# A change to a kernel

A Trainium2 kernel in raw Bass. Each change is traced through the code before it is run; then its result is given, and at the end why.

## The inputs

From the reference program:

~~~python
kernel_name = 'mk_flamingo_gated_d1_seqx_r4_05d586'
~~~

The reference program's inputs, by name, type and shape:

~~~text
x: float32 [16, 128, 256]
ctx_1024: float32 [16, 128, 256]
fside_BxS2_0: float32 [16, 128]
itok_BxS2_0_7: int32 [16, 128]
mask_BxS2_bf0: bool [16, 128]
g_xattn: float32 [1]
g_ffn: float32 [1]
L0_xattn_Wq: float32 [256, 256]
L0_xattn_Wk_b: float32 [8, 256, 256]
L0_xattn_Wv_b: float32 [8, 256, 256]
L0_xattn_Wo: float32 [256, 256]
L0_xattn_bo: float32 [256]
L0_ffn_w_router: float32 [256]
L0_ffn_W_qkv: float32 [768, 256]
L0_ffn_W_out: float32 [256, 256]
L0_ffn_g1: float32 [256]
L0_ffn_g2: float32 [256]
L0_ffn_W1: float32 [682, 256]
L0_ffn_W2: float32 [682, 256]
L0_ffn_W3: float32 [256, 682]
~~~

## The kernel

This version passes the check below. Parts that the changes do not touch are left out, as marked.

~~~python
import numpy as np
import concourse.bass as bass
from concourse import mybir
from contextlib import ExitStack
F32 = mybir.dt.float32
BF16 = mybir.dt.bfloat16
I32 = mybir.dt.int32
U32 = mybir.dt.uint32
U8 = mybir.dt.uint8
ALU = mybir.AluOpType
ACT = mybir.ActivationFunctionType
AX = mybir.AxisListType
P = 128
B = 16
D = 256
KC = D // P
H = 16
HD = D // H
G = 4
C = H // G
SLOT = P // G
E = 8
NTILE = B + E
DFF = 682
FC = 6
DFFP = FC * P
# ... lines 27 to 30 left out
NS = 2
NB = B // NS
UN = 4
TILE_BITS = P.bit_length() - 1
def at_least(eng, sem, n):
    if not (isinstance(n, int) and n == 0):
        eng.wait_ge(sem, n)
def turns(eng, n, body):
    body(0)
    with eng.Fori(1, n) as i:
        body(i)
def build(nc, x, ctx_in, times, times_t, bucket_t, pad, pad_t, g_x, g_f, wq, wkv, wo, bo,
          w_router, wqkv_t, wout_t, g1, g2, w1t, w2t, w3t, out):
    stack = ExitStack()
    with stack:
        def sb(name, shape, dt=F32):
            return stack.enter_context(nc.sbuf_tensor(name, shape, dt))
        def pair(name, shape, dt=F32):
            return [sb(f"{name}{s}", shape, dt) for s in range(NS)]
        def sem(name):
            return stack.enter_context(nc.semaphore(name))
        def sems(name, n=NS):
            return [sem(f"{name}{s}") for s in range(n)]
# ... lines 54 to 60 left out
        neg_half = sb("neg_half", [P, 2])
# ... lines 62 to 74 left out
        wo_pad = sb("wo_pad", [P, C, D])
# ... lines 76 to 79 left out
        wout_pad = sb("wout_pad", [P, C, D])
        w1_pad = sb("w1_pad", [P, KC, DFFP])
        w2_pad = sb("w2_pad", [P, KC, DFFP])
        w3_pad = sb("w3_pad", [P, FC, D])
# ... lines 84 to 107 left out
        expert_f = sb("expert_f", [1, NTILE])
        expert_i = sb("expert_i", [1, NTILE], I32)
        slot_lo_u = sb("slot_lo_u", [P, B], U32)
        slot_hi_u = sb("slot_hi_u", [P, B], U32)
        slot_lo = sb("slot_lo", [P, B])
        slot_hi = sb("slot_hi", [P, B])
        table_cols = sb("table_cols", [P, NTILE], U32)
        tile_index = sb("tile_index", [P, UN], U32)
# ... lines 116 to 121 stand in the diff
        x_bias = pair("x_bias", [P, D])
        stats = pair("stats", [P, 6])
        mean_var = pair("mean_var", [P, 2])
        pow_in = pair("pow_in", [P, 2])
        pow_out = pair("pow_out", [P, 2])
        any_open = pair("any_open", [P, 1])
        q_rstd = pair("q_rstd", [P, 1])
        neg_l = pair("neg_l", [P, P], BF16)
        neg_t = pair("neg_t", [P, P], BF16)
# ... lines 131 to 134 left out
        q_t = pair("q_t", [P, C, P])
        k_t = pair("k_t", [P, C, P])
        q_aug = pair("q_aug", [P, C, P])
        max_pad = pair("max_pad", [P, C, G, SLOT])
        probs = pair("probs", [P, G, C, P])
# ... lines 140 to 142 left out
        attn_t = pair("attn_t", [P, C, P])
# ... lines 144 to 166 left out
        banks = [stack.enter_context(nc.psum_tensor(f"bank{i}", [P, 512], F32)) for i in range(8)]
        def bank(s, g):
            return banks[4 * s + g]
# ... lines 170 to 189 left out
        table_ready = sem("table_ready")
        index_ready = sem("index_ready")
        ctx_gathered = sems("ctx_gathered", UN)
        ctx_turned = sems("ctx_turned", UN)
        ctx_t_ready = sems("ctx_t_ready", UN)
        kv_in_psum = sems("kv_in_psum", UN)
        kv_copied = sems("kv_copied", UN)
        kv_stored = sems("kv_stored", UN)
# ... lines 198 to 203 stand in the diff
        x_bias_ready = sems("x_bias_ready")
        dve_step = sems("dve_step")
        pow_asked = sems("pow_asked")
        pow_ready = sems("pow_ready")
        masks_ready = sems("masks_ready")
        xn_ready = sems("xn_ready")
        xn_in_psum = sems("xn_in_psum")
        xn_t_ready = sems("xn_t_ready")
        q_in_psum = sems("q_in_psum")
        k_in_psum = sems("k_in_psum")
        v_in_psum = sems("v_in_psum")
        q_t_ready = sems("q_t_ready")
        k_t_ready = sems("k_t_ready")
# ... lines 217 to 222 left out
        pv_ready = sems("pv_ready")
# ... lines 224 to 235 left out
        ff_b_ready = sems("ff_b_ready")
# ... lines 237 to 245 left out
        def _(sp):
            sp.dma_start(bucket_i[:, :], bucket_t).then_inc(bucket_loaded, 16)
            sp.dma_start(wkv_sb[:, :, :, :].rearrange("p a e n -> p (a e n)"), wkv).then_inc(wkv_loaded, 16)
            def load_x(s, it):
                sp.dma_start(x_sb[s][:, :], x[bass.ds(NS * it + s, 1), :, :].rearrange("a p d -> (a p) d")
                             ).then_inc(x_loaded[s], 16)
# ... lines 252 to 262 left out
            sp.dma_start(w2_pad[:, :, 0:DFF], w2t.rearrange("(k p) n -> p k n", p=P)).then_inc(weights_loaded, 16)
# ... lines 264 to 266 left out
            sp.dma_start(w3_pad[:, 0:FC - 1, :], w3t[0:(FC - 1) * P, :].rearrange("(k p) n -> p k n", p=P)).then_inc(weights_loaded, 16)
            sp.wait_ge(dve_const, 1)
            for g in range(G):
                for dst, src in ((wo_pad, wo), (wout_pad, wout_t)):
                    sp.dma_start(dst[SLOT * g:SLOT * g + HD, :, :],
                                 src.rearrange("(c g j) n -> g j c n", c=C, g=G)[g]).then_inc(weights_loaded, 16)
            sp.dma_start(w3_pad[0:DFF - (FC - 1) * P, FC - 1, :], w3t[(FC - 1) * P:DFF, :]).then_inc(weights_loaded, 16)
            with sp.Fori(2, NTILE // UN) as i:
                store_tiles(i)
            def half(it, s, has_x, has_z, more):
                if has_z:
                    sp.wait_ge(out_ready[s], it)
                    sp.dma_start(out[bass.ds(NS * (it - 1) + s, 1), :, :].rearrange("a p d -> (a p) d"), y_out[s][:, :]
                                 ).then_inc(out_stored[s], 16)
                if has_x and more:
                    sp.wait_ge(x_bias_ready[s], it + 1)
                    sp.wait_ge(xn_ready[s], it + 1)
                    load_x(s, it + 1)
            def rows(it, first=False, last=False, more=True):
                for s in range(NS):
                    half(it, s, not last, not first, more)
            rows(0, first=True)
            with sp.Fori(1, NB - 1) as it:
                rows(it)
            rows(NB - 1, more=False)
            rows(NB, last=True)
            for s in range(NS):
                sp.wait_ge(out_stored[s], 16 * NB)
# ... lines 295 to 297 left out
        def _(pool):
# ... lines 299 to 303 left out
            pool.affine_select(out=before_b[:, :], in_=before_b[:, :], compare_op=ALU.is_gt, fill=0.0,
                               base=0, pattern=[[1, P]], channel_multiplier=-1)
            pool.affine_select(out=scan_keep[:, :, :], in_=scan_keep[:, :, :], compare_op=ALU.not_equal, fill=0.0,
                               base=0, pattern=[[0, E], [1, B]], channel_multiplier=0).then_inc(routing_consts, 1)
            pool.iota(token_ids_i[:, :], pattern=[[P, B]], base=0, channel_multiplier=1).then_inc(pool_const, 1)
            pool.iota(tile_marks[:, :], pattern=[[P, B]], base=0, channel_multiplier=0,
                      allow_small_or_imprecise_dtypes=True)
            pool.iota(tile_ids[:, :], pattern=[[1, NTILE]], base=0, channel_multiplier=0,
                      allow_small_or_imprecise_dtypes=True)
            pool.iota(places[:, :], pattern=[[1, P]], base=0, channel_multiplier=0,
# ... lines 314 to 320 left out
            pool.memset(neg_half[:, :], -0.5)
            pool.wait_ge(pool_const, 7)
            pool.affine_select(out=ident[:, :], in_=ident[:, :], compare_op=ALU.not_equal, fill=1.0,
                               base=0, pattern=[[-1, P]], channel_multiplier=1).then_inc(pool_const, 1)
            pool.affine_select(out=later_neg[:, :], in_=later_neg[:, :], compare_op=ALU.is_gt, fill=0.0,
                               base=0, pattern=[[1, P]], channel_multiplier=-1)
            pool.affine_select(out=earlier_neg[:, :], in_=earlier_neg[:, :], compare_op=ALU.is_gt, fill=0.0,
                               base=0, pattern=[[-1, P]], channel_multiplier=1)
            for g in range(G):
                ins = pool.affine_select(out=minus_one_rows[:, :], in_=minus_one_rows[:, :], compare_op=ALU.not_equal,
                                         fill=-1.0, base=-(SLOT * g + HD), pattern=[[0, 1]], channel_multiplier=1)
                ins.then_inc(pool_const, 1)
# ... lines 333 to 346 left out
            def hold():
                pool.wait_ge(table_ready, 1)
            def carry(n):
                at_least(pool, pool_carried, n)
                pool.tensor_tensor(pool_held[:, :], neg_half[0:1, 0:1], neg_half[0:1, 0:1], ALU.add).then_inc(pool_carried, 1)
            def gather_tiles(i):
                hold()
                for j in range(UN):
                    at_least(pool, ctx_gathered[j], 16 * i)
                pool.tensor_copy(tile_index[:, :], table_cols[:, bass.ds(UN * i, UN)]).then_inc(index_ready, 1)
                for j in range(UN):
                    pool.wait_ge(index_ready, i + 1)
                    at_least(pool, ctx_turned[j], i)
                    carry(UN * i + j)
                    pool.indirect_dma_start(out=tile_ctx[j][:, :], out_offset=None, in_=ctx_in,
                                            in_offset=bass.IndirectOffsetOnAxis(ap=tile_index[:, j:j + 1], axis=0)
                                            ).then_inc(ctx_gathered[j], 16)
            turns(pool, NTILE // UN, gather_tiles)
            def gather_kv(s, it):
                pool.tensor_copy(kv_index[s][:, :], slot_u[:, bass.ds(NS * it + s, 1)]).then_inc(kv_index_ready[s], 1)
                pool.wait_ge(kv_index_ready[s], it + 1)
                carry(NTILE + NS * it + s)
                pool.indirect_dma_start(out=kv_raw[s][:, :], out_offset=None, in_=kv_sorted,
# ... lines 370 to 375 stand in the diff
                                 ).then_inc(v1_ready[s], 1)
            def add_bias(s, it):
# ... lines 378 to 423 stand in the diff
            act.dma_start(gates_raw[:, 1:2], g_f.rearrange("(a n) -> a n", a=1).to_broadcast([P, 1])).then_inc(small_loaded, 16)
            act.dma_start(g1_col[:, :], g1).then_inc(small_loaded, 16)
            act.dma_start(g2_col[:, :], g2).then_inc(small_loaded, 16)
            act.dma_start(time_cols[:, :], times_t).then_inc(small_loaded, 16)
            act.dma_start(pad_cols[:, :], pad_t).then_inc(small_loaded, 16)
            act.dma_start(router_row[:, :], w_router.rearrange("(a n) -> a n", a=1).to_broadcast([P, D])).then_inc(small_loaded, 16)
            act.dma_start(bias_row[:, :], bo.rearrange("(a n) -> a n", a=1).to_broadcast([P, D])).then_inc(small_loaded, 16)
            act.wait_ge(small_loaded, 16 * 8)
# ... lines 432 to 436 left out
                                   ACT.Copy).then_inc(ctx_t_ready[j], 1)
            turns(act, NTILE // UN, copy_tiles)
            def three(t):
                return t.rearrange("p (k m) -> p k m", k=KC)
            def copy_xn(s, it):
                act.wait_ge(xn_in_psum[s], it + 1)
                act.activation(xn_t[s][:, :, :], three(bank(s, 0)[:, 0:D]), ACT.Copy).then_inc(xn_t_ready[s], 1)
            def copy_q(s, u):
# ... lines 445 to 453 stand in the diff
                act.activation(v2[s][:, :, 0:HD], bank(s, 3)[:, 0:D].rearrange("p (h d) -> p h d", h=H),
                               ACT.Copy).then_inc(v2_ready[s], 1)
            def exponentials(s, u):
                act.wait_ge(scores_t_ready[s], u + 1)
                for g in (3, 0, 1, 2):
                    act.activation(probs[s][:, g, :, :], bank(s, g)[:, :].rearrange("p (c m) -> p c m", c=C),
                                   ACT.Exp, scale=SCALE).then_inc(probs_ready[s], 1)
            def copy_h(s, it):
                act.wait_ge(h_in_psum[s], it + 1)
                act.activation(h_t[s][:, :, :], three(bank(s, 3)[:, 0:D]), ACT.Copy).then_inc(h_t_ready[s], 1)
            def copy_h2(s, it):
                act.wait_ge(h2_in_psum[s], it + 1)
                act.activation(h2_t[s][:, :, :], three(bank(s, 0)[:, 0:D]), ACT.Copy).then_inc(h2_t_ready[s], 1)
            def tanh_half(s, it):
                act.wait_ge(ff_a_ready[s], it + 1)
# ... lines 469 to 506 stand in the diff
            pe.wait_ge(onehot_ready, 1)
            pe.matmul(banks[6][:, 0:P], before_b[:, :], onehot_b[:, :, :], start=True, stop=True)
            pe.matmul(banks[7][:, 0:P], ones_b[:, :], onehot_b[:, :, :], start=True, stop=True).then_inc(counts_ready, 1)
            for b in range(B):
                if b % 4 == 0:
                    pe.wait_ge(places_ready, b // 4 + 1)
                ins = pe.matmul(banks[5][:, 0:NTILE], at_place[:, b, :], id_of_tile[:, b, :], start=(b == 0), stop=(b == B - 1))
            ins.then_inc(table_in_psum, 1)
            def turn(dst, src):
                for k in range(KC):
                    ins = pe.transpose(dst[:, k * P:(k + 1) * P], src[:, k * P:(k + 1) * P], ident[:, :])
                return ins
# ... lines 519 to 521 left out
            def project_tile(j, i):
                expert = nc.tensor.value_load(expert_i[0:1, bass.ds(UN * i + j, 1)], min_val=0, max_val=E - 1)
                pe.wait_ge(ctx_t_ready[j], i + 1)
                at_least(pe, kv_copied[j], i)
                for k in range(KC):
                    ins = pe.matmul(banks[2 + j][:, :], tile_ctx_t[j % 2][:, k, :],
                                    wkv_sb[:, k, bass.ds(expert, 1), :].rearrange("p a n -> p (a n)"),
                                    start=(k == 0), stop=(k == KC - 1))
                ins.then_inc(kv_in_psum[j], 1)
# ... lines 531 to 540 left out
                        turn_tile(j + 1, i)
                    project_tile(j, i)
            turns(pe, NTILE // UN, tiles)
            def turn_xn(s, it):
                pe.wait_ge(xn_ready[s], it + 1)
                turn(bank(s, 0), xn[s]).then_inc(xn_in_psum[s], 1)
            def project_pad(dst, w, act_t, chunks=range(C)):
                for c in chunks:
                    for k in range(KC):
# ... lines 550 to 559 stand in the diff
                pe.wait_ge(xn_t_ready[s], it + 1)
                ins = project_pad(bank(s, 1), wq_pad, xn_t[s], chunks)
                if chunks[-1] == C - 1:
                    ins.then_inc(q_in_psum[s], 1)
            def head(t, c, g):
                return t[SLOT * g:SLOT * g + SLOT, c, :]
            def add_mask(s, g, half, mask):
                pe.matmul(bank(s, g)[:, half * 2 * P:(half + 1) * 2 * P].rearrange("p (c m) -> p c m", c=2), ident_b[:, :],
                          mask[:, :].unsqueeze(1).to_broadcast([P, 2, P]), start=True, stop=False, skip_group_check=True)
            def products(s, c, a, b):
                for g in range(G):
                    ins = pe.matmul(bank(s, g)[:, c * P:(c + 1) * P], head(a[s], c, g), head(b[s], c, g),
                                    start=False, stop=True, skip_group_check=True)
                return ins
            def scores_first(s, u, z_count=0):
                pe.wait_ge(masks_ready[s], u + 1)
                pe.wait_ge(q_t_ready[s], u + 1)
                pe.wait_ge(k_t_ready[s], u + 1)
                for g in range(G):
                    if g == G - 1:
                        at_least(pe, x3_ready[s], z_count)
                    add_mask(s, g, 0, neg_l[s])
                for c in (0, 1):
                    products(s, c, q_t, k_t)
                for g in range(G):
                    add_mask(s, g, 1, neg_l[s])
            def scores_chunk(s, c):
                ins = products(s, c, q_t, k_t)
                if c == C - 1:
                    ins.then_inc(scores_ready[s], 1)
            def turn_max(s, u):
                pe.wait_ge(max_ready[s], u + 1)
                for c in range(C):
                    ins = pe.transpose(bank(s, 0)[:, c * P:(c + 1) * P],
                                       max_pad[s][:, c, :, :].rearrange("p g w -> p (g w)"), ident[:, :])
                ins.then_inc(max_in_psum[s], 1)
            def scores_turned_first(s, u):
                for g in (1, 2, 3, 0):
                    if g == 0:
                        pe.wait_ge(q_aug_ready[s], u + 1)
# ... lines 600 to 607 stand in the diff
                    ins.then_inc(scores_t_ready[s], 1)
            def weigh_values(s, u, v):
                pe.wait_ge(probs_ready[s], G * u + G)
                for c in range(C):
                    for g in range(G):
                        ins = pe.matmul(bank(s, 0)[SLOT * g:SLOT * g + SLOT, c * P:(c + 1) * P], v[s][:, G * c + g, :],
                                        probs[s][:, g, c, :], start=True, stop=True)
                ins.then_inc(pv_ready[s], 1)
            def mix_heads(s, u, w):
                pe.wait_ge(attn_t_ready[s], u + 1)
                for c in range(C):
                    ins = pe.matmul(bank(s, 2)[:, 0:D], attn_t[s][:, c, :], w[:, c, :], start=(c == 0), stop=(c == C - 1))
                ins.then_inc(mixed_ready[s], 1)
# ... lines 621 to 626 left out
            def q_and_k_layer2(s, it):
                pe.wait_ge(h_t_ready[s], it + 1)
                project_pad(bank(s, 1), wq2_pad, h_t[s]).then_inc(q_in_psum[s], 1)
                project_pad(bank(s, 2), wk2_pad, h_t[s]).then_inc(k_in_psum[s], 1)
            def v_layer2(s, it):
                for k in range(KC):
                    ins = pe.matmul(bank(s, 3)[:, 0:D], h_t[s][:, k, :], wv2[:, k, :], start=(k == 0), stop=(k == KC - 1))
                ins.then_inc(v_in_psum[s], 1)
# ... lines 635 to 637 left out
            def ff_place(s, n, first, second):
                return (bank(s, first)[:, n * P:(n + 1) * P] if n < 4 else bank(s, second)[:, (n - 4) * P:(n - 3) * P])
            def ff_up(s, w, first, second, chunks, done=None):
                for n in chunks:
                    for k in range(KC):
                        ins = pe.matmul(ff_place(s, n, first, second), w[:, k, n * P:(n + 1) * P], h2_t[s][:, k, :],
                                        start=(k == 0), stop=(k == KC - 1))
                if done is not None:
                    ins.then_inc(done[s], 1)
            def ff_down(s, it, bk, chunks, done=None):
                pe.wait_ge(hidden_ready[s], it + 1)
                for n in chunks:
                    ins = pe.matmul(bk[:, 0:D], hidden[s][:, n * P:(n + 1) * P], w3_pad[:, n, :],
                                    start=(n in (FF_FIRST[0], FF_REST[0])), stop=(n in (FF_FIRST[-1], FF_REST[-1])),
                                    skip_group_check=True)
                if done is not None:
                    ins.then_inc(done[s], 1)
# ... lines 655 to 679 stand in the diff
                if has_x and has_y:
                    q_layer1(s, it, (3,))
                if has_z:
                    ff_down(s, it - 1, bank(s, 3), (0,))
                if has_y:
                    scores_chunk(t, 2)
                if has_z:
                    ff_down(s, it - 1, bank(s, 3), (1,), ff_first_ready)
                if has_y:
                    scores_chunk(t, 3)
                if has_x:
                    scores_first(s, u, it if has_z else 0)
                    if has_y:
                        scores_chunk(s, 2)
                        turn_max(t, v)
                    else:
                        scores_chunk(s, 2)
                    scores_chunk(s, 3)
                elif has_y:
# ... lines 699 to 704 stand in the diff
                if has_y:
                    scores_turned_chunk(t, 3)
                if has_x:
                    scores_turned_first(s, u)
                if has_z:
                    pe.wait_ge(probs_ready[t], G * v + 1)
                    ff_down(s, it - 1, bank(t, 3), (2,))
# ... lines 712 to 726 stand in the diff
                    ff_down(s, it - 1, bank(t, 3), (5,), ff_ready)
                if has_y:
                    pe.wait_ge(h2_t_ready[t], y_it + 1)
                    ff_up(t, w1_pad, 1, 2, range(3))
                if has_x:
                    mix_heads(s, u, wo_pad)
                if has_y:
# ... lines 734 to 754 stand in the diff
        @block.vector
        def _(dve):
            dve.memset(wo_pad[:, :, :], 0.0)
            dve.memset(wout_pad[:, :, :], 0.0)
            dve.memset(w3_pad[:, FC - 1, :], 0.0).then_inc(dve_const, 1)
            dve.wait_ge(bucket_loaded, 16)
            for e in range(E):
                ins = dve.tensor_scalar(onehot[:, e, :], bucket_i[:, :], float(e), None, ALU.is_equal)
            ins.then_inc(route, 1)
# ... lines 764 to 768 left out
            dve.tensor_tensor_scan(totals_scan[:, :, :].rearrange(flat), scan_keep[:, :, :].rearrange(flat),
                                   banks[7][:, 0:P], 0.0, ALU.mult, ALU.add).then_inc(route, 1)
# ... lines 771 to 776 left out
            dve.tensor_tensor(rank[:, :, :].rearrange(flat), rank[:, :, :].rearrange(flat), banks[6][:, 0:P],
                              ALU.add).then_inc(route, 1)
            dve.tensor_reduce(tiles_e[:, :], over[:, :, :], AX.X, ALU.add).then_inc(route, 1)
            dve.wait_ge(route, 6)
            dve.tensor_tensor_scan(tiles_end[:, :], ones_e[:, :], tiles_e[:, :], 0.0, ALU.mult, ALU.add).then_inc(route, 1)
# ... lines 782 to 786 left out
            dve.scalar_tensor_tensor(rank[:, :, :], tiles_base[:, :].unsqueeze(2).to_broadcast([P, E, B]), float(P),
                                     rank[:, :, :], ALU.mult, ALU.add).then_inc(route, 1)
            dve.tensor_reduce(expert_f[:, :], past[:, :, :], AX.X, ALU.add).then_inc(route, 1)
# ... lines 790 to 793 left out
            dve.tensor_reduce(slot_f[:, :], rank[:, :, :].rearrange("p e b -> p b e"), AX.X, ALU.add).then_inc(route, 1)
# ... lines 795 to 815 left out
            for t in (w1_pad, w2_pad):
                ins = dve.memset(t[:, :, DFF:DFFP], 0.0)
            ins.then_inc(dve_const, 1)
            dve.wait_ge(dve_const, 2)
            def copy_tiles(i):
                for j in range(UN):
                    dve.wait_ge(kv_in_psum[j], i + 1)
                    at_least(dve, kv_stored[j], 16 * i)
# ... lines 824 to 826 left out
            dve.wait_ge(weights_loaded, 16 * (6 + 2 * G))
# ... lines 828 to 832 left out
            for k in range(KC):
# ... lines 834 to 836 left out
                dve.tensor_scalar(wv2[:, k, :], raw_qkv[:, k, 2 * D:3 * D], g1_col[:, k:k + 1], None, ALU.mult)
                dve.tensor_scalar(w1_pad[:, k, 0:DFF], w1_pad[:, k, 0:DFF], g2_col[:, k:k + 1], None, ALU.mult)
                dve.tensor_scalar(w2_pad[:, k, 0:DFF], w2_pad[:, k, 0:DFF], g2_col[:, k:k + 1], None, ALU.mult)
            dve.wait_ge(rows_loaded, 32)
            dve.tensor_scalar(open_rows[:, :], pad_rows[:, :], -NEG, NEG, ALU.mult, ALU.add)
            dve.tensor_scalar(open_cols[:, :], pad_cols[:, :], -NEG, NEG, ALU.mult, ALU.add)
            dve.wait_ge(gates_ready, 1)
            dve.tensor_scalar(bias_row[:, :], bias_row[:, :], gates[:, 0:1], None, ALU.mult).then_inc(weights_ready, 1)
# ... lines 845 to 852 stand in the diff
                ins.then_inc(dve_step[s], 1)
            def last_step(s):
                dve.wait_ge(dve_step[s], base[s] + count[s])
            def moments(s, src):
                step(s, dve.bn_stats(stats[s][:, :], src))
                last_step(s)
                dve.memset(dve_held[:, :], 0.0)
                step(s, dve.bn_aggr(mean_var[s][:, :], stats[s][:, :]))
                last_step(s)
                step(s, dve.tensor_scalar(pow_in[s][:, 0:1], mean_var[s][:, 1:2], LN_EPS, None, ALU.add))
                last_step(s)
                dve.scalar_tensor_tensor(pow_in[s][:, 1:2], pow_in[s][:, 0:1], RMS_EPS, mean_var[s][:, 1:2],
                                         ALU.mult, ALU.add).then_inc(pow_asked[s], 1)
            def time_masks(s, it):
                b = NS * it + s
                t_row = time_rows[:, bass.ds(b * P, P)]
                t_col = time_cols[:, bass.ds(b, 1)]
                step(s, dve.scalar_tensor_tensor(neg_l[s][:, :], t_row, t_col, open_rows[:, bass.ds(b * P, P)],
                                                 ALU.is_le, ALU.mult))
                dve.tensor_scalar(neg_t[s][:, :], t_row, t_col, open_cols[:, bass.ds(b, 1)], ALU.is_ge, ALU.mult
                                  ).then_inc(masks_ready[s], 1)
                last_step(s)
                step(s, dve.tensor_reduce(any_open[s][:, :], neg_l[s][:, :], AX.X, ALU.max))
            def normalise_x(s, it):
                dve.wait_ge(pow_ready[s], 3 * it + 1)
                last_step(s)
                step(s, dve.scalar_tensor_tensor(q_rstd[s][:, :], any_open[s][:, :], 0.0, pow_out[s][:, 0:1],
                                                 ALU.is_equal, ALU.mult))
                last_step(s)
                dve.tensor_scalar(xn[s][:, :], x_sb[s][:, :], mean_var[s][:, 0:1], q_rstd[s][:, 0:1],
                                  ALU.subtract, ALU.mult).then_inc(xn_ready[s], 1)
            def maxima(s, u):
                dve.wait_ge(scores_ready[s], u + 1)
                for g in range(G):
                    ins = dve.tensor_reduce(max_pad[s][:, :, g, HD], bank(s, g)[:, :].rearrange("p (c m) -> p c m", c=C),
                                            AX.X, ALU.max)
                ins.then_inc(max_ready[s], 1)
            def join_max(s, u):
                dve.wait_ge(max_in_psum[s], u + 1)
                dve.tensor_tensor(q_aug[s][:, :, :], bank(s, 0)[:, :].rearrange("p (c m) -> p c m", c=C), q_t[s][:, :, :],
                                  ALU.add).then_inc(q_aug_ready[s], 1)
            def divide(s, u):
                dve.wait_ge(pv_ready[s], u + 1)
# ... lines 896 to 904 left out
            def residual1(s, it):
                dve.wait_ge(mixed_ready[s], 2 * it + 1)
                dve.wait_ge(x_bias_ready[s], it + 1)
                at_least(dve, out_ready[s], it)
                step(s, dve.scalar_tensor_tensor(x1[s][:, :], bank(s, 2)[:, 0:D], gates[:, 0:1], x_bias[s][:, :],
                                                 ALU.mult, ALU.add))
                last_step(s)
                dve.memset(dve_held[:, :], 0.0).then_inc(x1_ready[s], 1)
            def normalise_x1(s, it):
# ... lines 914 to 919 left out
                step(s, dve.tensor_tensor_reduce(junk[s][:, :], y[s][:, :], router_row[:, :], 1.0, 0.0, ALU.mult,
                                                 ALU.add, score[s][:, 0:1]))
                last_step(s)
                dve.tensor_copy(score_wide[s][:, :], score[s][:, 0:1].to_broadcast([P, P])).then_inc(score_ready[s], 1)
            def rank_masks(s, it):
# ... lines 925 to 934 left out
                dve.tensor_tensor(neg_t[s][:, :], mask_a[s][:, :], mask_b[s][:, :], ALU.min).then_inc(masks_ready[s], 1)
            def residual2(s, it):
                dve.wait_ge(mixed_ready[s], 2 * it + 2)
                step(s, dve.tensor_tensor(x2[s][:, :], bank(s, 2)[:, 0:D], y[s][:, :], ALU.add))
                last_step(s)
                step(s, dve.tensor_tensor_reduce(junk[s][:, :], x2[s][:, :], x2[s][:, :], 1.0 / D, 0.0, ALU.mult,
                                                 ALU.add, score[s][:, 0:1]))
                last_step(s)
                dve.tensor_scalar(pow_in[s][:, :], score[s][:, 0:1].to_broadcast([P, 2]), RMS_EPS, None, ALU.add
# ... lines 944 to 947 left out
            def swiglu(s, it):
                dve.wait_ge(tanh_ready[s], it + 1)
                dve.scalar_tensor_tensor(silu_a[s][:, 0:512], tanh_a[s][:, 0:512], 1.0, bank(s, 1)[:, :], ALU.add, ALU.mult)
                step(s, dve.scalar_tensor_tensor(silu_a[s][:, 512:DFFP], tanh_a[s][:, 512:DFFP], 1.0,
                                                 bank(s, 2)[:, 0:DFFP - 512], ALU.add, ALU.mult))
                dve.wait_ge(ff_b_ready[s], it + 1)
# ... lines 954 to 957 left out
            def residual3_first(s, it):
                dve.wait_ge(ff_first_ready[s], it + 1)
                dve.tensor_tensor(x3[s][:, :], bank(s, 3)[:, 0:D], x2[s][:, :], ALU.add).then_inc(x3_ready[s], 1)
            def residual3(s, it):
                dve.wait_ge(ff_ready[s], it + 1)
                dve.wait_ge(x3_ready[s], it + 1)
                step(s, dve.tensor_tensor(x4[s][:, :], bank(1 - s, 3)[:, 0:D], x3[s][:, :], ALU.add))
                at_least(dve, out_stored[s], 16 * it)
                last_step(s)
                dve.scalar_tensor_tensor(y_out[s][:, :], x4[s][:, :], gates[:, 1:2], x1[s][:, :], ALU.mult, ALU.add
# ... lines 968 to 983 stand in the diff
                    residual3_first(s, it - 1)
                if has_y:
                    maxima(t, 2 * y_it + 1)
                    join_max(t, 2 * y_it + 1)
                if has_x:
                    maxima(s, 2 * it)
# ... lines 990 to 1019 stand in the diff
_ORDER = ["x", "ctx", "times", "times_t", "bucket_t", "pad", "pad_t", "g_x", "g_f", "wq", "wkv", "wo", "bo",
          "w_router", "wqkv_t", "wout_t", "g1", "g2", "w1t", "w2t", "w3t"]
def kernel(x, ctx_1024, fside_BxS2_0, itok_BxS2_0_7, mask_BxS2_bf0, g_xattn, g_ffn, L0_xattn_Wq, L0_xattn_Wk_b,
           L0_xattn_Wv_b, L0_xattn_Wo, L0_xattn_bo, L0_ffn_w_router, L0_ffn_W_qkv, L0_ffn_W_out, L0_ffn_g1,
           L0_ffn_g2, L0_ffn_W1, L0_ffn_W2, L0_ffn_W3):
    import concourse.bacc as bacc
    from concourse.bass_utils import run_bass_kernel_spmd
    lay = lambda a: np.ascontiguousarray(a)
    wkv = np.concatenate([np.asarray(L0_xattn_Wk_b), np.asarray(L0_xattn_Wv_b)], axis=-1)
# ... lines 1029 to 1049 left out
~~~

## The check

Each version is built for the chip and then run in the instruction-level simulator with its race detector on. The run must end, and the outputs must be finite and agree with the reference within bounds. A version can fail by a data race, a semaphore race, a deadlock, NaN or inf, wrong values, a read of memory that it has not written, or a refusal by the build. The simulator fills memory that was never written with NaN and refuses most reads of bytes that still belong to an earlier tile.

## Change 1, to the kernel above

~~~diff
--- before.py
+++ after.py
@@ -116,6 +116,7 @@
         x_sb = pair("x_sb", [P, D])
         kv_index = pair("kv_index", [P, 1], U32)
         kv_raw = pair("kv_raw", [P, 2 * D])
+        kv_held = pair("kv_held", [1, 1])
         k_pad = pair("k_pad", [P, H, SLOT])
         v1 = pair("v1", [P, H, SLOT])
         v2 = pair("v2", [P, H, SLOT])
@@ -198,6 +199,7 @@
         x_loaded = sems("x_loaded")
         kv_index_ready = sems("kv_index_ready")
         kv_gathered = sems("kv_gathered")
+        kv_carried = sems("kv_carried")
         k_pad_ready = sems("k_pad_ready")
         v1_ready = sems("v1_ready")
         v2_ready = sems("v2_ready")
@@ -370,6 +372,11 @@
                                         in_offset=bass.IndirectOffsetOnAxis(ap=kv_index[s][:, 0:1], axis=0)
                                         ).then_inc(kv_gathered[s], 16)
             def spread_kv(s, it):
+                pool.wait_ge(kv_gathered[s], 16 * it + 16)
+                at_least(pool, k_in_psum[s], 2 * it)
+                at_least(pool, pv_ready[s], 2 * it)
+                at_least(pool, kv_carried[s], it)
+                pool.tensor_tensor(kv_held[s][:, :], neg_half[0:1, 0:1], neg_half[0:1, 0:1], ALU.add).then_inc(kv_carried[s], 1)
                 pool.tensor_copy(k_pad[s][:, :, 0:HD], kv_raw[s][:, 0:D].rearrange("p (h d) -> p h d", h=H)
                                  ).then_inc(k_pad_ready[s], 1)
                 pool.tensor_copy(v1[s][:, :, 0:HD], kv_raw[s][:, D:2 * D].rearrange("p (h d) -> p h d", h=H)
@@ -378,46 +385,48 @@
                 pool.wait_ge(x_loaded[s], 16 * it + 16)
                 at_least(pool, x1_ready[s], it)
                 pool.tensor_tensor(x_bias[s][:, :], x_sb[s][:, :], bias_row[:, :], ALU.add).then_inc(x_bias_ready[s], 1)
-            def power(s, it, k, first=False):
+            def power(s, it, k):
                 if k == 0:
                     at_least(pool, h2_ready[s], it)
                 pool.wait_ge(pow_asked[s], 3 * it + k + 1)
-                if k == 0 and not first:
-                    pool.wait_ge(kv_gathered[s], 16 * it + 16)
-                    at_least(pool, k_in_psum[s], 2 * it)
-                    at_least(pool, pv_ready[s], 2 * it)
                 pool.tensor_tensor(pow_out[s][:, :], pow_in[s][:, :], neg_half[:, :], ALU.pow).then_inc(pow_ready[s], 1)
-            power(0, 0, 0, first=True)
+            def keys_and_values(s, it, more):
+                spread_kv(s, it)
+                if more:
+                    hold()
+                    pool.wait_ge(v1_ready[s], it + 1)
+                    gather_kv(s, it + 1)
+            power(0, 0, 0)
             hold()
             for j in range(UN):
                 pool.wait_ge(kv_stored[j], 16 * (NTILE // UN))
             for s in range(NS):
                 gather_kv(s, 0)
             pool.wait_ge(weights_ready, 1)
-            pool.wait_ge(kv_gathered[0], 16)
-            def half(it, s, has_x, y_it, more):
-                if has_x:
-                    if s > 0 or y_it is not None:
-                        power(s, it, 0)
-                    spread_kv(s, it)
-                    add_bias(s, it)
-                    if more:
-                        hold()
-                        pool.wait_ge(v1_ready[s], it + 1)
-                        gather_kv(s, it + 1)
+            keys_and_values(0, 0, True)
+            add_bias(0, 0)
+            def half(it, s, has_x, y_it, f_it, more):
+                t = 1 - s
+                if f_it is not None:
+                    keys_and_values(t, f_it, more)
                 if y_it is not None:
-                    power(1 - s, y_it, 2)
+                    power(t, y_it, 2)
+                if f_it is not None:
+                    power(t, f_it, 0)
                 if has_x:
                     power(s, it, 1)
-            def rows(it, first=False, last=False, more=True):
-                half(it, 0, not last, None if first else it - 1, more)
-                if not last:
-                    half(it, 1, True, it, more)
+                if f_it is not None:
+                    add_bias(t, f_it)
+            def rows(it, first=False, left=2):
+                half(it, 0, left >= 0, None if first else it - 1, it if left >= 0 else None, left >= 1)
+                if left >= 0:
+                    half(it, 1, True, it, it + 1 if left >= 1 else None, left >= 2)
             rows(0, first=True)
-            with pool.Fori(1, NB - 1) as it:
+            with pool.Fori(1, NB - 2) as it:
                 rows(it)
-            rows(NB - 1, more=False)
-            rows(NB, last=True)
+            rows(NB - 2, left=1)
+            rows(NB - 1, left=0)
+            rows(NB, left=-1)
         @block.scalar
         def _(act):
             act.dma_start(gates_raw[:, 0:1], g_x.rearrange("(a n) -> a n", a=1).to_broadcast([P, 1])).then_inc(small_loaded, 16)
@@ -445,9 +454,9 @@
                 act.wait_ge(q_in_psum[s], u + 1)
                 act.activation(q_t[s][:, :, :], bank(s, 1)[:, :].rearrange("p (c m) -> p c m", c=C),
                                ACT.Copy).then_inc(q_t_ready[s], 1)
-            def copy_k(s, u):
+            def copy_k(s, u, src):
                 act.wait_ge(k_in_psum[s], u + 1)
-                act.activation(k_t[s][:, :, :], bank(s, 2)[:, :].rearrange("p (c m) -> p c m", c=C),
+                act.activation(k_t[s][:, :, :], src[:, :].rearrange("p (c m) -> p c m", c=C),
                                ACT.Identity, bias=minus_one_rows[:, 0:1]).then_inc(k_t_ready[s], 1)
             def copy_v(s, it):
                 act.wait_ge(v_in_psum[s], it + 1)
@@ -469,38 +478,38 @@
                 act.activation(tanh_a[s][:, 0:512], bank(s, 1)[:, :], ACT.Tanh, scale=0.5)
                 act.activation(tanh_a[s][:, 512:DFFP], bank(s, 2)[:, 0:DFFP - 512], ACT.Tanh, scale=0.5
                                ).then_inc(tanh_ready[s], 1)
-            def half(it, s, has_x, y_it):
+            def half(it, s, has_x, y_it, f_it):
                 t = 1 - s
                 if y_it is not None:
                     copy_q(t, 2 * y_it + 1)
-                    copy_k(t, 2 * y_it + 1)
+                    copy_k(t, 2 * y_it + 1, bank(t, 2))
                 if has_x:
                     copy_xn(s, it)
                 if y_it is not None:
                     copy_v(t, y_it)
-                if has_x and y_it is not None:
-                    copy_k(s, 2 * it)
+                if has_x:
                     copy_q(s, 2 * it)
-                elif has_x:
-                    copy_q(s, 2 * it)
-                    copy_k(s, 2 * it)
                 if y_it is not None:
                     exponentials(t, 2 * y_it + 1)
                 if has_x:
                     exponentials(s, 2 * it)
+                if f_it is not None:
+                    copy_k(t, 2 * f_it, bank(s, 1))
                 if y_it is not None:
                     copy_h2(t, y_it)
                     tanh_half(t, y_it)
                 if has_x:
                     copy_h(s, it)
-            def rows(it, first=False, last=False):
-                half(it, 0, not last, None if first else it - 1)
-                if not last:
-                    half(it, 1, True, it)
+            def rows(it, first=False, left=1):
+                half(it, 0, left >= 0, None if first else it - 1, it if left >= 0 else None)
+                if left >= 0:
+                    half(it, 1, True, it, it + 1 if left >= 1 else None)
+            copy_k(0, 0, bank(1, 1))
             rows(0, first=True)
-            with act.Fori(1, NB) as it:
+            with act.Fori(1, NB - 1) as it:
                 rows(it)
-            rows(NB, last=True)
+            rows(NB - 1, left=0)
+            rows(NB, left=-1)
         @block.tensor
         def _(pe):
             pe.wait_ge(routing_consts, 1)
@@ -550,10 +559,10 @@
                         ins = pe.matmul(dst[:, c * P:(c + 1) * P], w[:, k, c * P:(c + 1) * P], act_t[:, k, :],
                                         start=(k == 0), stop=(k == KC - 1))
                 return ins
-            def turn_k(s, it):
+            def turn_k(s, it, dst):
                 pe.wait_ge(k_pad_ready[s], it + 1)
                 for c in range(C):
-                    ins = pe.transpose(bank(s, 2)[:, c * P:(c + 1) * P],
+                    ins = pe.transpose(dst[:, c * P:(c + 1) * P],
                                        k_pad[s][:, G * c:G * c + G, :].rearrange("p g w -> p (g w)"), ident[:, :])
                 ins.then_inc(k_in_psum[s], 1)
             def q_layer1(s, it, chunks):
@@ -600,8 +609,11 @@
                     add_mask(s, g, 0, neg_t[s])
                 for c in (0, 1):
                     products(s, c, k_t, q_aug)
+            def scores_turned_second(s):
                 for g in range(G):
                     add_mask(s, g, 1, neg_t[s])
+                for c in (2, 3):
+                    scores_turned_chunk(s, c)
             def scores_turned_chunk(s, c):
                 ins = products(s, c, k_t, q_aug)
                 if c == C - 1:
@@ -655,25 +667,24 @@
             pe.wait_ge(weights_ready, 1)
             pe.wait_ge(pads_ready, 2 * NS)
             FF_FIRST, FF_REST = (0, 1), (2, 3, 4, 5)
-            def half(it, s, has_x, y_it, has_z):
+            def half(it, s, has_x, y_it, has_z, f_it):
                 t = 1 - s
                 has_y = y_it is not None
                 u, v = 2 * it, (2 * y_it + 1 if has_y else None)
+                if has_y and has_x:
+                    pe.wait_ge(k_t_ready[s], u + 1)
                 if has_y:
                     q_and_k_layer2(t, y_it)
                 if has_z:
                     pe.wait_ge(hidden_ready[s], it)
                 if has_x:
                     turn_xn(s, it)
-                    if has_y:
-                        turn_k(s, it)
                 if has_y:
                     v_layer2(t, y_it)
                 if has_x and has_y:
                     q_layer1(s, it, (0, 1, 2))
                 elif has_x:
                     q_layer1(s, it, (0, 1, 2, 3))
-                    turn_k(s, it)
                 if has_y:
                     pe.wait_ge(v2_ready[t], y_it + 1)
                     scores_first(t, v)
@@ -699,6 +710,8 @@
                     turn_max(t, v)
                 if has_y:
                     scores_turned_first(t, v)
+                    for g in range(G):
+                        add_mask(t, g, 1, neg_t[t])
                     scores_turned_chunk(t, 2)
                 if has_x:
                     turn_max(s, u)
@@ -712,15 +725,18 @@
                 if has_y:
                     weigh_values(t, v, v2)
                 if has_x:
-                    scores_turned_chunk(s, 2)
-                    scores_turned_chunk(s, 3)
+                    scores_turned_second(s)
+                if has_z:
+                    ff_down(s, it - 1, bank(t, 3), (3,))
                 if has_y:
                     mix_heads(t, v, wout_pad)
                 if has_z:
-                    ff_down(s, it - 1, bank(t, 3), (3, 4))
+                    ff_down(s, it - 1, bank(t, 3), (4,))
                 if has_x:
                     pe.wait_ge(v1_ready[s], it + 1)
                     weigh_values(s, u, v1)
+                if f_it is not None:
+                    turn_k(t, f_it, bank(s, 1))
                 if has_y:
                     turn_h2(t, y_it)
                 if has_z:
@@ -734,21 +750,23 @@
                     ff_up(t, w1_pad, 1, 2, range(3, FC), ff_a_ready)
                     if has_z:
                         pe.wait_ge(out_ready[s], it)
-                    ff_up(t, w2_pad, 3, 0, range(5))
+                    ff_up(t, w2_pad, 3, 0, range(4))
                 if has_x:
                     turn_h(s, it)
                 if has_y:
-                    ff_up(t, w2_pad, 3, 0, range(5, FC), ff_b_ready)
+                    ff_up(t, w2_pad, 3, 0, range(4, FC), ff_b_ready)
                 if has_x:
                     turn_score(s, it)
-            def rows(it, first=False, last=False):
-                half(it, 0, not last, None if first else it - 1, not first)
-                if not last:
-                    half(it, 1, True, it, not first)
+            def rows(it, first=False, left=1):
+                half(it, 0, left >= 0, None if first else it - 1, not first, it if left >= 0 else None)
+                if left >= 0:
+                    half(it, 1, True, it, not first, it + 1 if left >= 1 else None)
+            turn_k(0, 0, bank(1, 1))
             rows(0, first=True)
-            with pe.Fori(1, NB) as it:
+            with pe.Fori(1, NB - 1) as it:
                 rows(it)
-            rows(NB, last=True)
+            rows(NB - 1, left=0)
+            rows(NB, left=-1)
             ff_down(1, NB - 1, bank(1, 3), FF_FIRST, ff_first_ready)
             pe.wait_ge(x3_ready[0], NB)
             ff_down(1, NB - 1, bank(0, 3), FF_REST, ff_ready)
@@ -845,8 +863,8 @@
             dve.wait_ge(weights_ready, 1)
             with dve.Fori(3, NTILE // UN) as i:
                 copy_tiles(i)
-            X_STEPS, Y_STEPS, Z_STEPS = 15, 8, 2
-            ROW_STEPS = X_STEPS + Y_STEPS + Z_STEPS
+            F_STEPS, X_STEPS, Y_STEPS, Z_STEPS = 6, 9, 8, 2
+            ROW_STEPS = F_STEPS + X_STEPS + Y_STEPS + Z_STEPS
             base, count = [0] * NS, [0] * NS
             def step(s, ins):
                 count[s] += 1
@@ -968,16 +986,11 @@
                                          ).then_inc(out_ready[s], 1)
             dve.wait_ge(consts_ready, 1)
             dve.wait_ge(pads_ready, 2 * NS)
-            def half(it, s, has_x, y_it, has_z):
+            def half(it, s, has_x, y_it, has_z, f_it):
                 t = 1 - s
-                has_y = y_it is not None
+                has_y, has_f = y_it is not None, f_it is not None
                 if has_z:
                     swiglu(s, it - 1)
-                if has_x:
-                    dve.wait_ge(x_loaded[s], 16 * it + 16)
-                    moments(s, x_sb[s][:, :])
-                    time_masks(s, it)
-                    normalise_x(s, it)
                 if has_y:
                     rank_masks(t, y_it)
                 if has_z:
@@ -990,30 +1003,44 @@
                     join_max(s, 2 * it)
                 if has_y:
                     divide(t, 2 * y_it + 1)
-                if has_y:
                     residual2(t, y_it)
+                if has_f:
+                    time_masks(t, f_it)
+                if has_y:
                     normalise_x2(t, y_it)
                 if has_x:
                     divide(s, 2 * it)
                 if has_z:
                     residual3(s, it - 1)
+                if has_f:
+                    dve.wait_ge(x_loaded[t], 16 * f_it + 16)
+                    moments(t, x_sb[t][:, :])
                 if has_x:
                     residual1(s, it)
                     moments(s, x1[s][:, :])
+                if has_f:
+                    normalise_x(t, f_it)
+                if has_x:
                     normalise_x1(s, it)
-            def rows(it, first=False, last=False):
-                count[:] = [0, 0]
+            def rows(it, first=False, left=1):
                 if not first:
-                    base[0], base[1] = ROW_STEPS * it - Z_STEPS, ROW_STEPS * it - Y_STEPS - Z_STEPS
-                half(it, 0, not last, None if first else it - 1, not first)
-                if not last:
-                    half(it, 1, True, it, not first)
-                    assert count[0] == ROW_STEPS - Z_STEPS * first, count
-                    assert count[1] == (X_STEPS if first else ROW_STEPS), count
+                    base[0] = ROW_STEPS * it - Z_STEPS + (F_STEPS if left >= 0 else 0)
+                    base[1] = ROW_STEPS * it - Y_STEPS - Z_STEPS
+                    count[:] = [0, 0]
+                half(it, 0, left >= 0, None if first else it - 1, not first, it if left >= 0 else None)
+                if left >= 0:
+                    half(it, 1, True, it, not first, it + 1 if left >= 1 else None)
+                    assert count[0] == ROW_STEPS + first * (F_STEPS - Z_STEPS) - (left < 1) * F_STEPS, count
+                    assert count[1] == (F_STEPS + X_STEPS if first else ROW_STEPS), count
+            time_masks(0, 0)
+            dve.wait_ge(x_loaded[0], 16)
+            moments(0, x_sb[0][:, :])
+            normalise_x(0, 0)
             rows(0, first=True)
-            with dve.Fori(1, NB) as it:
+            with dve.Fori(1, NB - 1) as it:
                 rows(it)
-            rows(NB, last=True)
+            rows(NB - 1, left=0)
+            rows(NB, left=-1)
             swiglu(1, NB - 1)
             residual3_first(1, NB - 1)
             residual3(1, NB - 1)
~~~

### Trace

1. Hunks in order.
 - SBUF: `kv_held` pair [1,1].
 - Semaphores: `kv_carried` pair.
 - Pool `spread_kv`: waits moved in from `power`, plus a small `tensor_tensor` into `kv_held`.
 - Pool schedule: `keys_and_values`, and new `half`/`rows` with `f_it` (the next tile of the other stream), `left`, and `Fori(1, NB - 2)`.
 - ACT: `copy_k` takes a source bank. Layer-1 K of stream t is read from `bank(s, 1)` after `exponentials(s)`. The first one comes from `bank(1, 1)`.
 - PE: `turn_k` takes a destination and moves after `weigh_values(s, u, v1)`. There is a new `k_t_ready` wait at the head of `half`, `scores_turned_second` is split off, and `ff_down`/`ff_up` chunks move.
 - DVE: F_STEPS 6, X_STEPS 9. `time_masks`, `moments(x)` and `normalise_x` run one half earlier, for stream t.

2. Does `bank(s, 1)` still hold live data when `turn_k(t, f_it, bank(s, 1))` writes it? It held the turned scores of s, read by ACT's Exp. `weigh_values(s, u, v1)`, just before, waits `probs_ready[s]` at `G * u + G`, so all four Exps have finished. The next writer is `q_and_k_layer2` of stream s in the next half. The new `pe.wait_ge(k_t_ready[s], u + 1)` there names the stream just copied: after half(0,0) it is `k_t_ready[1] >= 1`, which copy_k(1, 0) gives. After half(it,1) it is `k_t_ready[0] >= 2(it+1)+1`. Half(NB,0) lacks the wait, but half(NB-1,1) has `f_it` None, so nothing is pending.

3. The first one, `turn_k(0, 0, bank(1, 1))`, writes banks[5], which also held tile j = 3 (`banks[2 + j]`). `weights_ready` does not cover the DVE copies of trips 3 to 5, which come after it. The `k_pad_ready[0]` wait does: `spread_kv` waits for the gather, the gather is issued after `kv_stored[j] >= 16 * (NTILE // UN)`, and each store needs its DVE copy. The store loop's own wait is in left-out lines. Stream 1's q chunks reach bank(1,1) only after `scores_first(0, 0)` has waited `k_t_ready[0] >= 1`.

4. Is `k_t[t]` overwritten while layer 2 of t still reads it? `copy_k(t, 2 * f_it)` waits `k_in_psum[t] >= 2f+1`. That increment is on transposes which PE issues after `scores_turned_chunk(t, 3)`, and the Trainium skill's TensorE page states that matmuls complete in program order. Counts alternate layer 1 (2f+1) and layer 2 (2f+2), all raised by PE.

5. `k_pad`, `v1`, `kv_raw`. `spread_kv(t, f)` waits `kv_gathered[t] >= 16f+16`, `k_in_psum[t] >= 2f` (transposes of f-1 done) and `pv_ready[t] >= 2f` (`v1` last read at 2f-1, layer 2 at 2f). All three waits removed from `power` reappear here. The next gather waits `v1_ready[t] >= f+1`, so `kv_raw` has been read. `carry(NTILE + NS*it + s)` expects issue order: (0,0), (1,0), (0,1) from the prologue, (1,1) from half(0,0), (0,2) from half(0,1). At the end, (1,NB-1) comes from rows(NB-2) and nothing follows. Offsets 0, 1, 2, 3, 4 match. `kv_held` reads `neg_half`, a Pool memset from setup. Its operands are SBUF, legal for Pool, and its rewrites are ordered by `kv_carried`.

6. Step counts. F is time_masks 2 + moments 3 + normalise_x 1 = 6. X is the old 15 less 6 = 9. Stream 0 in the prologue and row 0: 6+9+8+6 = 29; the assert wants 25+4. Stream 1: 6+9 = 15. Row 1 bases: 25-2+6 = 29 and 25-8-2 = 15. A middle row adds 2+9+8+6 = 25 to each. Row NB-1 adds 19 to stream 0, and 29+25(NB-2)+19 = 25NB-2 is the base with `left = -1`. Stream 1 gives 25NB-10, also equal.

7. Masks. `time_masks(t, f_it)` rewrites `neg_l[t]` and `neg_t[t]`, which this half's layer 2 reads. It follows `residual2(t)`, which waits `mixed_ready[t] >= 2y+2`; on PE that lies after all scores of t. `masks_ready` goes 2y+2, then 2f+1, as the PE waits expect.

8. `pow_in`, `pow_out`, `mean_var`. `moments(t, x)` rewrites `pow_in[t]` after `normalise_x2(t)`, by which Pool's power 2 must have completed (its lines are partly left out, but h2 needs the result). `power(t, f, 0)` waits `h2_ready[t] >= f` before replacing `pow_out`. Power 1 overwrites it only when asked in the next half, after `normalise_x` and further `last_step` waits. `xn`'s read of `mean_var[t]` is followed by PE's use of `xn` before the next `bn_aggr`.

9. Loading x. `moments(0, it+1)` in half(it,1) needs `load_x(0, it+1)`, which SP issues after `out_ready[0] >= it`, `x_bias_ready[0] >= it+1` and `xn_ready[0] >= it+1`, all produced before that. For stream 1, the load of `it` follows `out_ready[1] >= it-1`, given in half(it-1,1), ahead of half(it,0). No circle forms, and `x_sb` is rewritten only after both readers.

10. Deadlock across engines in one half. Pool's order is spread(t), power(t,y,2), power(t,f,0), power(s,it,1). DVE asks in the order residual2(t), moments(t,x), moments(s,x1), so the orders agree. Pool's `pv_ready[t] >= 2f` comes from `weigh_values(t, v, v2)`, before PE's `turn_k`. PE gets `q_aug_ready[s]` from `join_max(s)`, placed before `divide(t)`. ACT runs copy_k(t) before copy_h2, and PE runs turn_k before turn_h2. `residual3` needs chunk 5, which follows turn_h2, fed by the earlier `normalise_x2`. `residual1` needs `mix_heads(s)`, which needs h2 and the division.

11. Accumulation flags. The half-1 mask with `start=True` clears a bank's bits, but products for c 0 and 1 are already issued, as in the order before; chunks 2 and 3 then find half-1 bits set. Between first and second for s, PE writes only bank(t,3) and bank(t,0). `ff_down` chunks 2 to 5 stay in ascending order in bank(t,3) with no start between them. `ff_up` chunk 4 still lands in bank(t,0), after `h2_t_ready`; only its place relative to `turn_h` changes.

12. Nothing found fails. The riskiest new access is K's transpose into the other stream's bank 1; it is closed by `probs_ready[s]` before it and `k_t_ready[s], u + 1` after it. The remaining risk lies in left-out lines such as `turn_h` and `normalise_x1`. The forecast is a pass.

Verdict before the run: it passes the check (chance of passing: 86 in 100).

### Result

The version passed the check.

## Why change 1 passed

A near version deadlocked:

~~~text
DeadlockException: Deadlock detected!
simulate(): machine quiescent with 34 timeline(s) still parked — deadlock:
  core 0 I-195: parked on SemWait { wait: SyncWait { sync_type: semaphore, id: 236, ant_name: Some("out_ready0"), wait_mode: sem_ge_imm, wait_value: Some(8), wait_reg: None }, receive_overhead_ns: 0 }
  core 0 I-2514: parked on SemWait { wait: SyncWait { sync_type: semaphore, id: 228, ant_name: Some("hidden_ready0"), wait_mode: sem_ge_imm, wait_value: Some(8), wait_reg: None }, receive_overhead_ns: 29 }
[cut]
~~~

From that version to this one:

~~~diff
--- before.py
+++ after.py
@@ -1025,5 +1025,6 @@
             def rows(it, first=False, left=1):
                 if not first:
-                    base[0], base[1] = ROW_STEPS * it - Z_STEPS + F_STEPS, ROW_STEPS * it - Y_STEPS - Z_STEPS
+                    base[0] = ROW_STEPS * it - Z_STEPS + (F_STEPS if left >= 0 else 0)
+                    base[1] = ROW_STEPS * it - Y_STEPS - Z_STEPS
                     count[:] = [0, 0]
                 half(it, 0, left >= 0, None if first else it - 1, not first, it if left >= 0 else None)
~~~

`last_step` waits `dve_step[s]` at the absolute value `base[s] + count[s]`, so each `base` must equal the increments already issued. That rule comes from the code. The risky row is the tail, `rows(NB, left=-1)`. Stream 0's six F steps for a tile run one half earlier, in `half(it, 1, ...)`, so a normal row starts with them already counted. No tile NB exists, so the tail must not add them.

With NB = 8, stream 0 gets 29 steps in the prologue and row 0, 25 in each of rows 1 to 6, and 19 in row 7, which makes 198. The passing line gives 25·8 − 2 + 0 = 198. The near version always added `F_STEPS`, giving 204. A `last_step(0)` after the tail's first step would then want 205 while only 199 can arrive.

The near message fits. `hidden_ready0` at 8 needs `swiglu(0, 7)`, and `out_ready0` at 8 needs `residual3(0, 7)`, both in that tail row. The vector engine's own parked wait is cut from the message, so naming it is likely only. The asserts sit under `if left >= 0` and test `count`, never `base`, so the build did not catch it.

The early K transpose of stream t into `bank(s, 1)` is bracketed by `probs_ready[s]` before it and by the next half's `k_t_ready[s]` wait after it, where `s` is then the stream that was t.

The trace in hindsight. The forecast was right. Step 6 decided it: it followed stream 0 through row NB-1's 19 steps and matched 25NB-2 to the base with `left = -1`, which is the expression the near version got wrong by 6. Recounted, its 29, 15, 19 and 25NB-10 hold, as do the gather offsets 0 to 4 in step 5 and the mask and K counts in steps 4 and 7. 

Steps 3, 8 and 12 leaned on left-out lines: the store loop's wait, `normalise_x2`, `turn_h` and `normalise_x1`. The pass settles those doubts for the simulator only; a chip run is not run.

To carry over. When work for the next tile is hoisted into an earlier pipeline row and waits use absolute step counts, recount the base for the drain row, where that hoisted work never ran. An assert on per-row counts does not test the base.
